# A change to a kernel

A Trainium2 kernel in raw Bass. Each change is traced through the code before it is run; then its result is given, and at the end why.

## The inputs

The reference program's inputs, by name, type and shape:

~~~text
x: float32 [64, 128, 128]
ctx_1024: float32 [64, 77, 128]
L0_attn_w_in: float32 [128, 128]
L0_attn_b_in: float32 [128]
L0_attn_conv_w: float32 [128, 128, 3]
L0_attn_conv_b: float32 [128]
L0_attn_A_log: float32 [128, 16]
L0_attn_D: float32 [128]
L0_attn_w_B: float32 [16, 128]
L0_attn_b_B: float32 [16]
L0_attn_w_C: float32 [16, 128]
L0_attn_b_C: float32 [16]
L0_attn_w_d1: float32 [8, 128]
L0_attn_b_d1: float32 [8]
L0_attn_w_d2: float32 [128, 8]
L0_attn_b_d2: float32 [128]
L0_attn_w_out: float32 [128, 128]
L0_attn_b_out: float32 [128]
L0_xattn_Wq: float32 [1024, 128]
L0_xattn_bq: float32 [1024]
L0_xattn_Wkv: float32 [2048, 128]
L0_xattn_bkv: float32 [2048]
L0_xattn_Wo: float32 [128, 1024]
L0_xattn_bo: float32 [128]
L0_ffn_w1: float32 [128, 512]
L0_ffn_b1: float32 [512]
L0_ffn_w2: float32 [512, 128]
L0_ffn_b2: float32 [128]
L1_attn_g1: float32 [128]
L1_attn_Wq: float32 [1024, 128]
L1_attn_Wkv: float32 [128, 128]
L1_attn_Wout: float32 [128, 1024]
L1_attn_g2: float32 [128]
L1_xattn_Wq: float32 [128, 128]
L1_xattn_bq: float32 [128]
L1_xattn_Wk: float32 [128, 128]
L1_xattn_bk: float32 [128]
L1_xattn_Wv: float32 [128, 128]
L1_xattn_bv: float32 [128]
L1_ffn_w1_w: float32 [512, 128]
L1_ffn_w1_s: float32 [512]
L1_ffn_w2_w: float32 [512, 128]
L1_ffn_w2_s: float32 [512]
L1_ffn_h1_w: float32 [512, 512]
L1_ffn_h1_s: float32 [512]
L1_ffn_h2_w: float32 [512, 512]
L1_ffn_h2_s: float32 [512]
L1_ffn_w3_w: float32 [128, 512]
L1_ffn_w3_s: float32 [128]
~~~

## The kernel

This version passes the check below. Parts that the changes do not touch are left out, as marked.

~~~python
from contextlib import ExitStack
import numpy as np
import concourse.bass as bass
from concourse import mybir
F32 = mybir.dt.float32
BF16 = mybir.dt.bfloat16
ALU = mybir.AluOpType
ACT = mybir.ActivationFunctionType
AX = mybir.AxisListType.X
BATCH, SEQ, C, CTX = 64, 128, 128, 77
TOK, CTOK = BATCH * SEQ, BATCH * CTX
EPS = 1e-5
STATES, RANK = 16, 8
HEADS, DH = 16, 64
PAIRS = HEADS // 2
# ... lines 16 to 22 left out
    def step(self, name):
        assert self.steps[self.turn] == name, (self.steps[self.turn], name)
        self.turn = (self.turn + 1) % len(self.steps)
        return self.sem, 1
    def at(self, name, r):
        return self.sem, len(self.steps) * r + self.steps.index(name) + 1
def begun(r):
    return not isinstance(r, int) or r >= 0
def at_columns(eng, first, n):
    return bass.ds(first if isinstance(first, int) else eng.snap(first), n)
def wait_all(eng, *marks):
    marks = [(sem, v if isinstance(v, int) else eng.snap(v)) for sem, v in marks]
    for sem, v in marks:
        eng.wait_ge(sem, v)
def drive(eng, groups, step):
    step(-1, 1, True, False, False)
    step(0, 0, True, True, False)
    step(1, 1, True, True, True)
    with eng.Fori(2, groups - 3, 2) as g:
        step(g, 0, True, True, True)
        step(g + 1, 1, True, True, True)
    step(groups - 2, 0, True, True, True)
    step(groups - 1, 1, False, True, True)
    step(groups, 0, False, False, True)
def ssm_phase(nc, S, W):
    NB = 4
    G = BATCH // NB
    N = NB * SEQ
    SLOTS = STATES
    xres = S["x"]
    with ExitStack() as ctx:
        def sb(name, shape, dt=F32):
            return ctx.enter_context(nc.sbuf_tensor("a_" + name, shape, dt))
        def ps(name, shape=(128, 512), dt=F32):
            return ctx.enter_context(nc.psum_tensor("a_" + name, list(shape), dt))
        def tr(name, steps):
            return Track(nc, ctx, "a_" + name, steps)
        xf = sb("xf", [128, 2, N])
        xt = sb("xt", [128, 2, N])
        xo = sb("xo", [128, 2, N])
# ... lines 63 to 82 left out
        t1 = sb("t1", [128, N])
        t2 = sb("t2", [128, N])
        t3 = sb("t3", [128, N])
        pb = [ps("pb0"), ps("pb1")]
        pc = [ps("pc0"), ps("pc1")]
        py = ps("py")
# ... lines 89 to 91 left out
        load = ctx.enter_context(nc.semaphore("a_load"))
# ... lines 93 to 95 left out
        vf = tr("vf", "sum sub ssum norm csum csub cssum cz clip silu gate relu delta")
        sf = tr("sf", "sq lnv rstd h conv csq clnv crstd e1 ln1 sg1 e2 ln2 sg2 bc hi absz ez lz mid")
        pef = tr("pef", "mean var h conv bc z")
# ... lines 99 to 113 left out
        def unit(g, p, k, lag, main, tail):
            if k >= lag:
                return (g, p, k - lag, SLOTS * g + k - lag) if main else None
            return (g - 1, 1 - p, k - lag + SLOTS, SLOTS * g + k - lag) if tail else None
# ... lines 118 to 414 left out
                            V.tensor_reduce(small[:, 0, :], b4(xf[:, 1 - p, :]), AX, ALU.add).then_inc(*vf.step("sum"))
# ... lines 416 to 436 left out
        def ps(name):
            return ctx.enter_context(nc.psum_tensor("p_" + name, [128, 512], F32))
# ... lines 439 to 443 left out
        made = Track(nc, ctx, "p_made", "wo ao xv f3")
# ... lines 445 to 447 left out
            def _(sp):
                sp.wait_ge(S["background"], 32)
# ... lines 450 to 470 left out
                V.tensor_scalar(cs3[:], S["center"], W["s3"], None, ALU.mult).then_inc(*vmade.step("cs3"))
# ... lines 472 to 484 left out
def cross_phase(nc, S, W):
    NB = 2
    G = BATCH // NB
    N = NB * SEQ
    NC = NB * CTX
    QH = 4
    SLOTS = NB * HEADS // QH
    xres = S["x"]
    with ExitStack() as ctx:
        def sb(name, shape, dt=F32):
            return ctx.enter_context(nc.sbuf_tensor("b_" + name, shape, dt))
        def ps(name):
            return ctx.enter_context(nc.psum_tensor("b_" + name, [128, 512], F32))
        def tr(name, steps):
            return Track(nc, ctx, "b_" + name, steps)
        xf = sb("xf", [128, 2, N])
        cf = sb("cf", [128, 2, NC])
        xt = sb("xt", [128, 2, N])
        xo = sb("xo", [128, 2, N])
        qt = sb("qt", [128, 2, PAIRS, N])
        kt = sb("kt", [128, 2, PAIRS, NB, 2, CTX])
        vv = sb("vv", [CTX, 2, NB, HEADS * DH])
        peak = sb("peak", [128, 4, QH])
        total = sb("total", [128, 4, QH])
        inv = sb("inv", [128, 4, QH])
        e = sb("e", [128, 4, QH * CTX])
        pn = sb("pn", [128, 2, QH * CTX])
        pt_sb = sb("pt_sb", [CTX, 2, QH * SEQ])
        attn = sb("attn", [128, 2, PAIRS, N])
        t2 = sb("t2", [128, N])
        t3 = sb("t3", [128, N])
        pscore = [ps("pscore0"), ps("pscore1")]
        ptr = [ps("ptr0"), ps("ptr1")]
        pattn = ps("pattn")
        pproj = [ps("pproj0"), ps("pproj1")]
        pout = ps("pout")
        load = ctx.enter_context(nc.semaphore("b_load"))
# ... lines 522 to 524 left out
        zeros = tr("zeros", "kt")
# ... lines 526 to 530 left out
        pes = tr("pes", "s")
        pet = tr("pet", "t")
        pea = tr("pea", "a")
# ... lines 534 to 539 left out
        peo = tr("peo", "out var")
        so = tr("so", "sq ln rstd")
        vo = tr("vo", "out")
# ... lines 543 to 546 left out
        def unit(g, p, k, lag, main, tail):
            if k >= lag:
                return (g, p, k - lag, SLOTS * g + k - lag) if main else None
            return (g - 1, 1 - p, k - lag + SLOTS, SLOTS * g + k - lag) if tail else None
        with nc.Block() as block:
# ... lines 552 to 578 left out
            def _(pool):
                gp = nc.gpsimd
                gp.memset(kt[:], 0.0).then_inc(*zeros.step("kt"))
                def step(g, p, front, main, tail):
                    for k in range(SLOTS):
                        if u := unit(g, p, k, 1, main, tail):
                            _, _, j, r = u
                            pool.wait_ge(*vsum.at("inv", r))
                            if begun(r - 2):
                                pool.wait_ge(*pet.at("t", r - 2))
                            gp.tensor_tensor(heads(pn[:, j % 2, :], CTX), heads(e[:, j % 4, :], CTX),
                                             over(inv[:, j % 4, :], CTX), ALU.mult).then_inc(*pnt.step("n"))
                drive(pool, G, step)
# ... lines 592 to 727 left out
            def _(dve):
                V = nc.vector
                def step(g, p, front, main, tail):
                    q = 1 - p
                    for k in range(SLOTS):
                        if u := unit(g, p, k, 4, main, tail):
                            gu, pu, j, r = u
# ... lines 735 to 746 left out
                        if u := unit(g, p, k, 0, main, tail):
                            _, _, j, r = u
                            dve.wait_ge(*pes.at("s", r))
                            scores = heads(pscore[j % 2][:, 0:QH * CTX], CTX)
# ... lines 751 to 770 left out
def gelu_phase(nc, S, W):
    NB = 4
    G = BATCH // NB
    N = NB * SEQ
# ... lines 775 to 777 left out
    with ExitStack() as ctx:
        def sb(name, shape, dt=F32):
            return ctx.enter_context(nc.sbuf_tensor("c_" + name, shape, dt))
        def ps(name):
            return ctx.enter_context(nc.psum_tensor("c_" + name, [128, 512], F32))
        def tr(name, steps):
            return Track(nc, ctx, "c_" + name, steps)
        xf = sb("xf", [128, 2, N])
        xt = sb("xt", [128, 2, N])
        xo = sb("xo", [128, 2, N])
# ... lines 788 to 795 left out
        t1 = sb("t1", [128, N])
        t2 = sb("t2", [128, N])
        t3 = sb("t3", [128, N])
# ... lines 799 to 802 left out
        load = ctx.enter_context(nc.semaphore("c_load"))
# ... lines 804 to 815 left out
        so = tr("so", "sq ln rstd")
        vo = tr("vo", "out")
# ... lines 818 to 820 left out
        peo = tr("peo", "center var")
        def unit(g, k, lag, main, tail):
            if k >= lag:
                return (g, k - lag, FC * g + k - lag) if main else None
            return (g - 1, k - lag + FC, FC * g + k - lag) if tail else None
# ... lines 826 to 837 left out
        with nc.Block() as block:
# ... lines 839 to 861 left out
            def _(pool):
                gp = nc.gpsimd
# ... lines 864 to 879 left out
            def _(pe):
                mm = nc.tensor.matmul
                def step(g, p, main, tail, late):
                    for k in range(FC):
# ... lines 884 to 898 left out
                        if u := unit(g, k, 3, main, tail):
                            gu, j, r = u
                            pu = p if k >= 3 else 1 - p
# ... lines 902 to 908 left out
            def _(act):
# ... lines 910 to 912 left out
                def step(g, p, main, tail, late):
                    for k in range(FC):
# ... lines 915 to 921 left out
                        if u := unit(g, k, 1, main, tail):
# ... lines 923 to 929 left out
                            A(gr[:, j % 2, :], left[:, j % 2, :], ACT.Gelu, bias=quarter[:]
                              ).then_inc(*knots.step("right"))
                        if late and k == 0:
                            act.wait_ge(*peo.at("center", g - 2))
                            A(t2[:], pc[:], ACT.Square).then_inc(*so.step("sq"))
                        if late and k == 2:
                            nc.scalar.preload_act_table_set("natural_log_exp_and_others")
                            act.wait_ge(*peo.at("var", g - 2))
                            A(t3[:], pv[:], ACT.Ln, bias=S["eps"]).then_inc(*so.step("ln"))
                            act.wait_ge(*so.at("ln", g - 2))
                            A(t3[:], t3[:], ACT.Exp, scale=-0.5).then_inc(*so.step("rstd"))
                            nc.scalar.preload_act_table_set("gelu_and_others")
                        if tail and k == 3:
                            act.wait_ge(*pe2.at("o", FC * g - 1))
                            A(ob[:], po[1 - p][:], ACT.Identity, bias=W["b2"]).then_inc(*sobias.step("o"))
                drive3(act, step)
            @block.vector
            def _(dve):
                V = nc.vector
                V.memset(quarter[:], 0.25).then_inc(*set_up.step("quarter"))
                def step(g, p, main, tail, late):
                    for k in range(FC):
                        if u := unit(g, k, 3, main, tail):
# ... lines 953 to 956 left out
                        if u := unit(g, k, 2, main, tail):
                            _, j, r = u
                            dve.wait_ge(*pdiff.at("d", r))
                            V.scalar_tensor_tensor(out=frac[:, j, :], in0=frac[:, j, :], scalar=4.0,
                                                   in1=gr[:, j % 2, :], op0=ALU.mult, op1=ALU.mult
                                                   ).then_inc(*vslope.step("t"))
                        if u := unit(g, k, 0, main, tail):
# ... lines 964 to 978 left out
                        if late and k == 3:
# ... lines 980 to 982 left out
                            V.tensor_tensor(xo[:, p, :], pc[:], t3[:], ALU.mult).then_inc(*vo.step("out"))
                        if tail and k == 3:
# ... lines 985 to 988 left out
                            if begun(g - 2):
                                dve.wait_ge(*peo.at("center", g - 2))
                            V.tensor_tensor(t1[:], ob[:], xt[:, 1 - p, :], ALU.add).then_inc(*vsum.step("s"))
                drive3(dve, step)
def causal_phase(nc, S, W):
# ... lines 994 to 1001 stand in the diff
    xres = S["x"]
# ... lines 1003 to 1010 stand in the diff
        xt = sb("xt", [128, 2, N])
        xo = sb("xo", [128, 2, N])
        xn = sb("xn", [128, N])
        u2 = sb("u2", [128, N])
# ... lines 1015 to 1043 stand in the diff
        pen = tr("pen", "n")
        sqt = tr("sqt", "sq")
        vmx = tr("vmx", "max")
# ... lines 1047 to 1063 stand in the diff
                return (g + 1, 1 - p, i, PIECES * (g + 1) + i) if front else None
            i += SLOTS
            if 0 <= i < PIECES:
                return (g, p, i, PIECES * g + i) if main else None
            return None
        with nc.Block() as block:
            @block.sync
            def _(sp):
                def step(g, p, front, main, tail):
                    q = 1 - p
                    if main:
                        here = at_columns(sp, g * N, N)
                        if begun(g - 1):
                            if begun(g - 2):
                                both = [(load_t, 16 * g), vo.at("sum", g - 2)]
                                wait_all(sp, *(both if p == 0 else reversed(both)))
                            else:
                                sp.wait_ge(load_t, 16 * g)
                        sp.dma_start(xt[:, p, :], xres[:, here]).then_inc(load_t, 16)
# ... lines 1083 to 1089 stand in the diff
                    if tail:
                        back = at_columns(sp, (g - 1) * N, N)
                        sp.wait_ge(*vo.at("out", g - 1))
                        sp.dma_start(xres[:, back], xo[:, q, :]).then_inc(store, 16)
# ... lines 1094 to 1106 stand in the diff
                            if begun(r - 1):
                                pe.wait_ge(*vmx.at("max", r - 1))
                            w = N if i == 0 else 2 * N
# ... lines 1110 to 1138 stand in the diff
                            gu, pu, i, r = u
                            if begun(r - 2):
                                pe.wait_ge(*vpt.at("unit", r - 2))
                            if i == 0:
                                op = mm(pq[k % 2][:, 0:N], W["ak"], xn[:], start=True, stop=True)
                            else:
                                for j in range(2):
                                    c = 2 * (i - 1) + j
# ... lines 1147 to 1188 stand in the diff
                A = nc.scalar.activation
                nc.scalar.preload_act_table_set("natural_log_exp_and_others")
                act.wait_ge(*made.at("shift", 0))
# ... lines 1192 to 1219 stand in the diff
                            gu, pu, i, r = u
                            w = N if i == 0 else 2 * N
                            act.wait_ge(*pep.at("p", r))
                            if begun(r - 2):
                                act.wait_ge(*pen.at("n", r - 2))
                            A(sq[:, k % 2, 0:w], pq[k % 2][:, 0:w], ACT.Square).then_inc(*sqt.step("sq"))
                        if u := piece(g, p, k, 1, front, main):
                            gu, pu, i, r = u
                            w = N if i == 0 else 2 * N
                            act.wait_ge(*vmx.at("max", r))
                            s = ln[:, (k - 1) % 2, 0:w]
# ... lines 1231 to 1250 stand in the diff
            @block.vector
# ... lines 1252 to 1262 stand in the diff
                        if u := piece(g, p, k, 2, front, main):
# ... lines 1264 to 1274 stand in the diff
                                                ).then_inc(*vpt.step("unit"))
                        if u := piece(g, p, k, 1, front, main):
                            gu, pu, i, r = u
                            w = N if i == 0 else 2 * N
                            low = 1e-24 if i == 0 else 1e-24 / 256
# ... lines 1280 to 1310 stand in the diff
                            V.tensor_tensor(t1[:], t1[:], xt[:, q, :], ALU.add).then_inc(*vo.step("sum"))
                        if tail and k == 7:
# ... lines 1313 to 1319 stand in the diff
    G = BATCH // NB
    N = NB * SEQ
    NC = NB * CTX
    xres = S["x"]
    with ExitStack() as ctx:
        def sb(name, shape, dt=F32):
            return ctx.enter_context(nc.sbuf_tensor("e_" + name, shape, dt))
        def ps(name):
            return ctx.enter_context(nc.psum_tensor("e_" + name, [128, 512], F32))
        def tr(name, steps):
            return Track(nc, ctx, "e_" + name, steps)
        xf = sb("xf", [128, 2, N])
        cf = sb("cf", [128, 2, NC])
        xt = sb("xt", [128, 2, N])
        xo = sb("xo", [128, 2, N])
        qt = sb("qt", [128, 2, N])
        kt = sb("kt", [128, 2, NC])
        vv = sb("vv", [CTX, 3 * 2, NB * 128])
        e = sb("e", [128, NC])
        pn = sb("pn", [128, NC])
        pt_sb = sb("pt_sb", [CTX, 2, N])
        small = sb("small", [128, 3, NB])
        t2 = sb("t2", [128, N])
        t3 = sb("t3", [128, N])
        pq = ps("pq")
# ... lines 1345 to 1350 left out
        load = ctx.enter_context(nc.semaphore("e_load"))
# ... lines 1352 to 1354 left out
        pef = tr("pef", "q k v")
        sf = tr("sf", "q k")
        vf = tr("vf", "v")
        pem = tr("pem", "s t")
        vm = tr("vm", "max sub sum inv")
        sm = tr("sm", "e p")
        gm = tr("gm", "n")
        peo = tr("peo", "out var")
        so = tr("so", "sq ln rstd")
        vo = tr("vo", "out")
        def heads(ap):
            return ap.rearrange("p (b k) -> p b k", b=NB)
        def over(ap):
            return ap.unsqueeze(2).to_broadcast([128, NB, CTX])
        with nc.Block() as block:
            @block.sync
            def _(sp):
                def step(g, p, front, main, tail):
                    q = 1 - p
                    if main:
                        here = at_columns(sp, g * N, N)
                        if begun(g - 1):
                            sp.wait_ge(*peo.at("out", g - 1))
# ... lines 1378 to 1441 left out
            def _(pool):
                def step(g, p, front, main, tail):
                    if main:
                        pool.wait_ge(*vm.at("inv", g))
                        if begun(g - 1):
                            pool.wait_ge(*pem.at("t", g - 1))
                        nc.gpsimd.tensor_tensor(heads(pn[:]), heads(e[:]), over(small[:, 2, :]), ALU.mult
                                                ).then_inc(*gm.step("n"))
                drive(pool, G, step)
# ... lines 1451 to 1477 left out
            def _(dve):
                V = nc.vector
                def step(g, p, front, main, tail):
                    q = 1 - p
                    if main:
                        dve.wait_ge(*pem.at("s", g))
                        scores = heads(psc[:, 0:NC])
# ... lines 1485 to 1490 left out
                        V.tensor_reduce(small[:, 1, :], heads(e[:]), AX, ALU.add).then_inc(*vm.step("sum"))
# ... lines 1492 to 1503 left out
def ffn_phase(nc, S, W):
    NB = 4
    G = BATCH // NB
    N = NB * SEQ
    SLOTS = 2 * FC
    xres = S["x"]
    with ExitStack() as ctx:
        def sb(name, shape, dt=F32):
            return ctx.enter_context(nc.sbuf_tensor("f_" + name, shape, dt))
        def ps(name):
            return ctx.enter_context(nc.psum_tensor("f_" + name, [128, 512], F32))
        def tr(name, steps):
            return Track(nc, ctx, "f_" + name, steps)
        xf = sb("xf", [128, 2, N])
        xt = sb("xt", [128, 2, N])
        xo = sb("xo", [128, 2, N])
# ... lines 1520 to 1523 left out
        t2 = sb("t2", [128, N])
        t3 = sb("t3", [128, N])
# ... lines 1526 to 1531 left out
        load = ctx.enter_context(nc.semaphore("f_load"))
        load_t = ctx.enter_context(nc.semaphore("f_load_t"))
        store = ctx.enter_context(nc.semaphore("f_store"))
        pef = tr("pef", "ab")
        sf = tr("sf", "tanh")
        vf = tr("vf", "half prod")
        pem = tr("pem", "h")
        sm = tr("sm", "gelu")
        peo = tr("peo", "out var")
        so = tr("so", "sq ln rstd")
        vo = tr("vo", "out")
        with nc.Block() as block:
# ... lines 1544 to 1608 left out
            def _(act):
                A = nc.scalar.activation
                nc.scalar.preload_act_table_set("gelu_and_others")
                def step(g, p, front, main, tail):
                    for k in range(SLOTS):
# ... lines 1614 to 1618 left out
                        if main:
# ... lines 1620 to 1624 left out
                            dst, scale = (hb, W["t1"]) if k < FC else (hc, W["t2"])
# ... lines 1626 to 1671 left out
        made = Track(nc, ctx, "s_made", "p")
        vmade = Track(nc, ctx, "s_vmade", "sel eps bz neg wd cw cb")
        amade = Track(nc, ctx, "s_amade", "a")
        W = S["W"]
        with nc.Block() as block:
            @block.sync
            def _(sp):
                sp.dma_start(S["consts"][:], A["consts"]).then_inc(loaded, 16)
                sp.dma_start(S["wa"][:], A["wa"]).then_inc(loaded, 16)
                sp.dma_start(eye[:], A["eye"]).then_inc(loaded, 16)
                sp.dma_start(d1[:], A["w_d1"]).then_inc(loaded, 16)
                sp.dma_start(d2[:], A["w_d2"]).then_inc(loaded, 16)
                sp.dma_start(bd1[:], A["b_d1"]).then_inc(loaded, 16)
                sp.dma_start(wo[:], A["w_out"]).then_inc(loaded, 16)
                sp.dma_start(S["x"][:], A["x"]).then_inc(loaded, 16)
                sp.dma_start(S["ctx"][:], A["ctx"]).then_inc(S["background"], 16)
                sp.dma_start(S["wb"][:], A["wb"]).then_inc(S["background"], 16)
                sp.wait_ge(loaded, 128)
            @block.tensor
            def _(pe):
                pe.wait_ge(loaded, 128)
                nc.tensor.matmul(pd[:, 0:128], d1[:], d2[:], start=True, stop=True)
                nc.tensor.matmul(pd[:, 128:129], d2[:], bd1[:], start=True, stop=True)
                nc.tensor.matmul(po[:, 0:128], wo[:], S["center"][:], start=True, stop=True)
                nc.tensor.matmul(po[:, 128:129], S["center"][:], W["b_out"], start=True, stop=True
                                 ).then_inc(*made.step("p"))
            @block.scalar
            def _(act):
                act.wait_ge(loaded, 128)
                nc.scalar.activation(S["neg_a"][:], W["A_log"], ACT.Exp).then_inc(*amade.step("a"))
            @block.vector
            def _(dve):
                V = nc.vector
                dve.wait_ge(loaded, 128)
                V.tensor_copy(S["sel"][:], eye[:].unsqueeze(2).to_broadcast([96, 32, 128])).then_inc(*vmade.step("sel"))
                V.memset(S["eps_t"][:], EPS).then_inc(*vmade.step("eps"))
                dve.wait_ge(*made.at("p", 0))
                V.tensor_tensor(S["b_delta"], pd[:, 128:129], W["b_d2"], ALU.add).then_inc(*vmade.step("bz"))
                dve.wait_ge(*amade.at("a", 0))
                V.tensor_scalar(S["neg_a"][:], S["neg_a"][:], -1.0, None, ALU.mult).then_inc(*vmade.step("neg"))
                V.tensor_copy(S["w_delta"][:], pd[:, 0:128]).then_inc(*vmade.step("wd"))
                V.tensor_copy(S["cw_out"][:], po[:, 0:128]).then_inc(*vmade.step("cw"))
                V.tensor_copy(S["c_bout"], po[:, 128:129]).then_inc(*vmade.step("cb"))
                dve.wait_ge(*vmade.at("cb", 0))
# ... lines 1716 to 1720 left out
            def _(sp):
                sp.wait_ge(S["background"], 32)
                sp.dma_start(out, S["x"][:]).then_inc(stored, 16)
                sp.wait_ge(stored, 16)
# ... lines 1725 to 1734 left out
    at, out = 0, {}
# ... lines 1736 to 1740 left out
    ctx = ExitStack()
    with ctx:
        def sb(name, shape, dt=F32):
            return ctx.enter_context(nc.sbuf_tensor(name, shape, dt))
        S, W = {}, {}
# ... lines 1746 to 1748 left out
        S["ctx"] = sb("ctx", [128, CTOK])
# ... lines 1750 to 1785 left out
    I = {k: _np.asarray(v) for k, v in inputs.items()}
# ... lines 1787 to 1816 left out
    center = one - f(1 / 128)
# ... lines 1818 to 1825 left out
    given, A = {}, {}
# ... lines 1827 to 1829 left out
        A[name] = nc.dram_tensor("in_" + name, a.shape, _mybir.dt.from_np(a.dtype), kind="ExternalInput").ap()
# ... lines 1831 to 1834 left out
~~~

## The check

Each version is built for the chip and then run in the instruction-level simulator with its race detector on. The run must end, and the outputs must be finite and agree with the reference within bounds. A version can fail by a data race, a semaphore race, a deadlock, NaN or inf, wrong values, a read of memory that it has not written, or a refusal by the build. The simulator fills memory that was never written with NaN and refuses most reads of bytes that still belong to an earlier tile. The race detector takes semaphore waits and drains, with what follows from them, as order. Queue order serves between TensorE's matmuls and transposes, except in the row-tile case below; on another engine it does not order a compute instruction's write after an earlier compute instruction's read, whatever the distance. It also counts as data races, when nothing orders them, two engines on one PSUM bank and 32-partition quadrant, reads included; two matmuls from different row tiles of one tiling mode into one bank and quadrant; and two Pool instructions in which different Q7 cores both read or both write the same 16 partitions, the cores being counted from each operand's start partition. A wait on an engine's compute instruction covers its earlier compute instructions. Most reads of SBUF or PSUM bytes last written under another tensor's name are refused, padding included.

## Change 1, to the kernel above

~~~diff
--- before.py
+++ after.py
@@ -994,8 +994,9 @@
     NB = 2
     G = BATCH // NB
     N = NB * SEQ
-    QH = 4
-    SLOTS = NB * HEADS // QH
+    SLOTS = 8
+    UNITS = SLOTS // 2
+    QP = PAIRS // 2
     PIECES = 1 + PAIRS // 2
     LAG0 = 2
     SHIFT = 30
@@ -1003,8 +1004,8 @@
     with ExitStack() as ctx:
         def sb(name, shape, dt=F32):
             return ctx.enter_context(nc.sbuf_tensor("d_" + name, shape, dt))
-        def ps(name):
-            return ctx.enter_context(nc.psum_tensor("d_" + name, [128, 512], F32))
+        def ps(name, width=512):
+            return ctx.enter_context(nc.psum_tensor("d_" + name, [128, width], F32))
         def tr(name, steps):
             return Track(nc, ctx, "d_" + name, steps)
         xf = sb("xf", [128, 2, N])
@@ -1015,29 +1016,29 @@
         u3 = sb("u3", [128, N])
         sq = sb("sq", [128, 2, 2 * N])
         ln = sb("ln", [128, 2, 2 * N])
-        kn = sb("kn", [128, 2, 2, N])
+        kn = sb("kn", [128, 2, N])
         qn = sb("qn", [128, 2, PAIRS, N])
-        vx = sb("vx", [128, 2, NB, 3 * DH])
-        mask = sb("mask", [128, QH, SEQ], BF16)
-        ident = sb("ident", [128, 128], BF16)
+        vv = sb("vv", [128, 2, NB, DH])
+        ones = sb("ones", [128, DH])
+        keep = sb("keep", [128, SEQ])
         shift = sb("shift", [128, 1])
-        pr = sb("pr", [128, 2, QH * SEQ])
-        den = sb("den", [128, 2, 2 * SEQ])
+        pr = sb("pr", [128, 2, 2, QP * SEQ])
+        den = sb("den", [128, QP * SEQ])
         attn = sb("attn", [128, 2, PAIRS, N])
         t1 = sb("t1", [128, N])
         t2 = sb("t2", [128, N])
         t3 = sb("t3", [128, N])
-        pscore = [ps("pscore0"), ps("pscore1")]
+        pscore = ps("pscore", 1024)
         pattn = ps("pattn")
+        pden = ps("pden")
         pq = [ps("pq0"), ps("pq1")]
         pn = ps("pn")
-        pl = ps("pl")
-        pout = ps("pout")
+        pm = ps("pm")
         load = ctx.enter_context(nc.semaphore("d_load"))
         load_t = ctx.enter_context(nc.semaphore("d_load_t"))
         store = ctx.enter_context(nc.semaphore("d_store"))
-        made = tr("made", "ones zeros mask ident shift")
-        pef = tr("pef", "center var v")
+        made = tr("made", "ones shift keep")
+        pef = tr("pef", "var v")
         sf = tr("sf", "sq ln rstd")
         vf = tr("vf", "xn v")
         pep = tr("pep", "p")
@@ -1047,17 +1048,18 @@
         spt = tr("spt", "ln rstd")
         vpt = tr("vpt", "unit")
         pes = tr("pes", "s")
-        ext = tr("ext", "e")
+        ext = tr("ext", "e0 e1")
+        gmt = tr("gmt", "m0 m1")
         pea = tr("pea", "a")
-        sdt = tr("sdt", "lo hi inv")
-        vat = tr("vat", "lo hi")
+        sdt = tr("sdt", "ln inv")
+        vat = tr("vat", "n")
         peo = tr("peo", "out var center var2")
         so = tr("so", "sq ln rstd sq2 ln2 rstd2")
         vo = tr("vo", "norm sum out")
-        def unit(g, p, k, lag, main, tail):
-            if k >= lag:
-                return (g, p, k - lag, SLOTS * g + k - lag) if main else None
-            return (g - 1, 1 - p, k - lag + SLOTS, SLOTS * g + k - lag) if tail else None
+        def unit(g, p, j, lag, main, tail):
+            if j >= lag:
+                return (g, p, j - lag, UNITS * g + j - lag) if main else None
+            return (g - 1, 1 - p, j - lag + UNITS, UNITS * g + j - lag) if tail else None
         def piece(g, p, k, lag, front, main):
             i = k - LAG0 - lag
             if 0 <= i < PIECES:
@@ -1083,7 +1085,7 @@
                     if front and not (isinstance(g, int) and g + 2 >= G):
                         ahead = at_columns(sp, (g + 2) * N, N)
                         if begun(g):
-                            wait_all(sp, (load, 16 * g + 32), pef.at("center", g))
+                            wait_all(sp, (load, 16 * g + 32), vf.at("xn", g))
                         else:
                             sp.wait_ge(load, 16)
                         sp.dma_start(xf[:, p, :], xres[:, ahead]).then_inc(load, 16)
@@ -1094,13 +1096,60 @@
                 sp.dma_start(xf[:, 0, :], xres[:, 0:N]).then_inc(load, 16)
                 drive(sp, G, step)
                 sp.wait_ge(store, 16 * G)
+            @block.gpsimd
+            def _(pool):
+                gp = nc.gpsimd
+                gp.memset(ones[:], 1.0).then_inc(*made.step("ones"))
+                gp.memset(shift[:], 0.5 * SHIFT * float(np.log(2.0))).then_inc(*made.step("shift"))
+                gp.memset(keep[:], 1.0).then_inc(*made.step("keep"))
+                pool.wait_ge(*made.at("keep", 0))
+                def step(g, p, front, main, tail):
+                    for j in range(UNITS):
+                        if main:
+                            r = UNITS * g + j
+                            for odd in range(2):
+                                pool.wait_ge(*ext.at(f"e{odd}", r))
+                                pool.wait_ge(*made.at("keep", 0))
+                                half = pr[:, j % 2, odd, :].rearrange("p (i t) -> p i t", i=QP)
+                                gp.affine_select(out=half, in_=half, pattern=[[0, QP], [1, SEQ]],
+                                                 compare_op=ALU.is_ge, fill=0.0, base=0, channel_multiplier=-1
+                                                 ).then_inc(*gmt.step(f"m{odd}"))
+                drive(pool, G, step)
             @block.tensor
             def _(pe):
                 mm = nc.tensor.matmul
                 pe.wait_ge(*made.at("shift", 0))
+                def scores(g, p, j, r):
+                    b, hh = j // 2, j % 2
+                    if begun(r - 1):
+                        pe.wait_ge(*ext.at("e1", r - 1))
+                    pe.wait_ge(*vpt.at("unit", PIECES * g + 2 + 2 * hh))
+                    for odd in range(2):
+                        half = slice(64 * odd, 64 * odd + 64)
+                        op = mm(pscore[:, 512 * odd:512 * (odd + 1)].rearrange("p (i t) -> p i t", i=QP),
+                                kn[half, p, SEQ * b:SEQ * (b + 1)],
+                                qn[half, p, QP * hh:QP * (hh + 1), SEQ * b:SEQ * (b + 1)], start=True, stop=True)
+                    op.then_inc(*pes.step("s"))
+                def weighted(g, p, j, r):
+                    b = j // 2
+                    pe.wait_ge(*gmt.at("m1", r))
+                    if begun(r - 1):
+                        pe.wait_ge(*vat.at("n", r - 1))
+                    if j == 0:
+                        pe.wait_ge(*vf.at("v", g))
+                    for bank, w in ((pattn, vv[:, p, b, :]), (pden, ones[:])):
+                        for odd in range(2):
+                            op = mm(bank[64 * odd:64 * odd + 64, :], w, pr[:, j % 2, odd, :], start=True, stop=True,
+                                    skip_group_check=True)
+                    op.then_inc(*pea.step("a"))
                 def step(g, p, front, main, tail):
                     q = 1 - p
                     for k in range(SLOTS):
+                        if k % 2 == 0:
+                            if u := unit(g, p, k // 2, 0, main, tail):
+                                scores(*u)
+                            if u := unit(g, p, k // 2, 1, main, tail):
+                                weighted(*u)
                         if u := piece(g, p, k, 1, front, main):
                             gu, pu, i, r = u
                             pe.wait_ge(*sqt.at("sq", r))
@@ -1110,29 +1159,12 @@
                             mm(pn[:, 0:w], S["pair"], sq[:, (k - 1) % 2, 0:w], start=True, stop=True
                                ).then_inc(*pen.step("n"))
                         if front and k == 0:
-                            pe.wait_ge(load, 16 * g + 32)
+                            pe.wait_ge(*sf.at("sq", g + 1))
+                            if begun(g - 2):
+                                pe.wait_ge(*so.at("ln2", g - 2))
                             if begun(g):
                                 pe.wait_ge(*vf.at("v", g))
-                            mm(pl[:, 0:N], S["center"], xf[:, q, :], start=True, stop=True).then_inc(*pef.step("center"))
-                        if u := unit(g, p, k, 2, main, tail):
-                            gu, pu, j, r = u
-                            b = j // 4
-                            pe.wait_ge(*ext.at("e", r))
-                            if begun(r - 1):
-                                pe.wait_ge(*vat.at("hi", r - 1))
-                            if j == 0:
-                                pe.wait_ge(*vf.at("v", gu))
-                            for odd in range(2):
-                                w = vx[:, pu, b, DH:3 * DH] if odd == 0 else vx[:, pu, b, 0:2 * DH]
-                                half = slice(2 * SEQ * odd, 2 * SEQ * (odd + 1))
-                                op = mm(pattn[:, half], w, pr[:, j % 2, half], start=True, stop=True)
-                            op.then_inc(*pea.step("a"))
-                        if tail and k == 6:
-                            pe.wait_ge(*vo.at("sum", g - 1))
-                            mm(pout[:, 0:N], S["center"], t1[:], start=True, stop=True).then_inc(*peo.step("center"))
-                        if tail and k == 7:
-                            pe.wait_ge(*so.at("sq2", g - 1))
-                            mm(pout[:, N:2 * N], S["mean"], t2[:], start=True, stop=True).then_inc(*peo.step("var2"))
+                            mm(pm[:, N:2 * N], S["mean"], u2[:], start=True, stop=True).then_inc(*pef.step("var"))
                         if front and k == 2:
                             pe.wait_ge(*vf.at("xn", g + 1))
                         if u := piece(g, p, k, 0, front, main):
@@ -1147,42 +1179,33 @@
                                     op = mm(pq[k % 2][:, N * j:N * (j + 1)], W["aq"][:, 128 * c:128 * (c + 1)], xn[:],
                                             start=True, stop=True)
                             op.then_inc(*pep.step("p"))
-                        if front and k == 3:
+                        if front and k == 2:
                             for b in range(NB):
-                                op = mm(pl[:, DH * b:DH * (b + 1)], xn[:, SEQ * b:SEQ * (b + 1)], W["av"],
-                                        start=True, stop=True)
+                                op = mm(pm[:, N + DH * b:N + DH * (b + 1)], xn[:, SEQ * b:SEQ * (b + 1)], W["av"],
+                                        start=True, stop=True, skip_group_check=True)
                             op.then_inc(*pef.step("v"))
-                        if u := unit(g, p, k, 0, main, tail):
-                            gu, pu, j, r = u
-                            b, c = j // 4, j % 4
-                            if begun(r - 2):
-                                pe.wait_ge(*ext.at("e", r - 2))
-                            pe.wait_ge(*vpt.at("unit", PIECES * gu + 1 + c))
-                            bank = pscore[j % 2]
-                            mm(bank[:], ident[:], mask[:].rearrange("p h t -> p (h t)"), start=True, stop=False,
-                               skip_group_check=True)
-                            for odd in range(2):
-                                op = mm(bank[:, 2 * SEQ * odd:2 * SEQ * (odd + 1)].rearrange("p (i t) -> p i t", i=2),
-                                        kn[:, pu, odd, SEQ * b:SEQ * (b + 1)],
-                                        qn[:, pu, 2 * c:2 * c + 2, SEQ * b:SEQ * (b + 1)],
-                                        start=False, stop=True, skip_group_check=True)
-                            op.then_inc(*pes.step("s"))
-                        if front and k == 0:
-                            pe.wait_ge(*sf.at("sq", g + 1))
-                            mm(pl[:, N:2 * N], S["mean"], u2[:], start=True, stop=True).then_inc(*pef.step("var"))
-                        if tail and 2 <= k <= 3:
-                            if k == 2:
-                                pe.wait_ge(*vat.at("hi", SLOTS * g - 1))
-                                if begun(g - 2):
-                                    pe.wait_ge(*vo.at("out", g - 2))
-                            for i in range(4 * k - 8, 4 * k - 4):
-                                op = mm(pout[:, 0:N], W["ao"][:, 128 * i:128 * (i + 1)], attn[:, q, i, :],
-                                        start=i == 0, stop=i == PAIRS - 1)
-                            if k == 3:
-                                op.then_inc(*peo.step("out"))
+                        if tail and k == 2:
+                            pe.wait_ge(*vat.at("n", UNITS * g - 1))
+                            if begun(g - 2):
+                                pe.wait_ge(*vo.at("out", g - 2))
+                            for i in range(PAIRS):
+                                op = mm(pm[:, 0:N], W["ao"][:, 128 * i:128 * (i + 1)], attn[:, q, i, :],
+                                        start=i == 0, stop=i == PAIRS - 1, skip_group_check=True)
+                            op.then_inc(*peo.step("out"))
                         if tail and k == 4:
                             pe.wait_ge(*so.at("sq", g - 1))
-                            mm(pout[:, N:2 * N], S["mean"], t2[:], start=True, stop=True).then_inc(*peo.step("var"))
+                            if front:
+                                pe.wait_ge(*vf.at("v", g + 1))
+                            mm(pm[:, N:2 * N], S["mean"], t2[:], start=True, stop=True, skip_group_check=True
+                               ).then_inc(*peo.step("var"))
+                        if tail and k == 6:
+                            pe.wait_ge(*vo.at("sum", g - 1))
+                            mm(pm[:, 0:N], S["center"], t1[:], start=True, stop=True, skip_group_check=True
+                               ).then_inc(*peo.step("center"))
+                        if tail and k == 7:
+                            pe.wait_ge(*so.at("sq2", g - 1))
+                            mm(pm[:, N:2 * N], S["mean"], t2[:], start=True, stop=True, skip_group_check=True
+                               ).then_inc(*peo.step("var2"))
                 drive(pe, G, step)
             @block.scalar
             def _(act):
@@ -1192,28 +1215,31 @@
                 def step(g, p, front, main, tail):
                     q = 1 - p
                     for k in range(SLOTS):
-                        if u := unit(g, p, k, 1, main, tail):
-                            _, _, j, r = u
-                            act.wait_ge(*pes.at("s", r))
-                            if begun(r - 2):
-                                act.wait_ge(*pea.at("a", r - 2))
-                            A(pr[:, j % 2, :], pscore[j % 2][:], ACT.Exp, scale=16.0).then_inc(*ext.step("e"))
-                        if u := unit(g, p, k, 2, main, tail):
-                            _, _, j, r = u
-                            act.wait_ge(*pea.at("a", r))
-                            if begun(r - 2):
-                                act.wait_ge(*vat.at("hi", r - 2))
-                            d = den[:, j % 2, :]
-                            A(d[0:64, :], pattn[64:128, 0:2 * SEQ], ACT.Ln).then_inc(*sdt.step("lo"))
-                            A(d[64:128, :], pattn[0:64, 2 * SEQ:4 * SEQ], ACT.Ln).then_inc(*sdt.step("hi"))
-                            act.wait_ge(*sdt.at("hi", r))
-                            A(d, d, ACT.Exp, scale=-1.0).then_inc(*sdt.step("inv"))
                         if front and k == 0:
-                            act.wait_ge(*pef.at("center", g + 1))
-                            A(u2[:], pl[:, 0:N], ACT.Square).then_inc(*sf.step("sq"))
-                        if front and k == 1:
+                            act.wait_ge(load, 16 * g + 32)
+                            if begun(g):
+                                act.wait_ge(*pef.at("var", g))
+                            A(u2[:], xf[:, q, :], ACT.Square).then_inc(*sf.step("sq"))
+                        if k % 2 == 0:
+                            if u := unit(g, p, k // 2, 0, main, tail):
+                                _, _, j, r = u
+                                act.wait_ge(*pes.at("s", r))
+                                if begun(r - 2):
+                                    act.wait_ge(*pea.at("a", r - 2))
+                                for odd in range(2):
+                                    A(pr[:, j % 2, odd, :], pscore[:, 512 * odd:512 * (odd + 1)], ACT.Exp, scale=16.0
+                                      ).then_inc(*ext.step(f"e{odd}"))
+                            if u := unit(g, p, k // 2, 1, main, tail):
+                                _, _, j, r = u
+                                act.wait_ge(*pea.at("a", r))
+                                if begun(r - 1):
+                                    act.wait_ge(*vat.at("n", r - 1))
+                                A(den[:], pden[:], ACT.Ln).then_inc(*sdt.step("ln"))
+                                act.wait_ge(*sdt.at("ln", r))
+                                A(den[:], den[:], ACT.Exp, scale=-1.0).then_inc(*sdt.step("inv"))
+                        if front and k == 0:
                             act.wait_ge(*pef.at("var", g + 1))
-                            A(u3[:], pl[:, N:2 * N], ACT.Ln, bias=S["eps"]).then_inc(*sf.step("ln"))
+                            A(u3[:], pm[:, N:2 * N], ACT.Ln, bias=S["eps"]).then_inc(*sf.step("ln"))
                             act.wait_ge(*sf.at("ln", g + 1))
                             A(u3[:], u3[:], ACT.Exp, scale=-0.5).then_inc(*sf.step("rstd"))
                         if u := piece(g, p, k, 0, front, main):
@@ -1231,20 +1257,20 @@
                             A(s, s, ACT.Ln, scale=float(2 ** SHIFT)).then_inc(*spt.step("ln"))
                             act.wait_ge(*spt.at("ln", r))
                             A(s, s, ACT.Exp, scale=-0.5, bias=shift[:]).then_inc(*spt.step("rstd"))
+                        if tail and k == 3:
+                            act.wait_ge(*peo.at("out", g - 1))
+                            A(t2[:], pm[:, 0:N], ACT.Square).then_inc(*so.step("sq"))
                         if tail and k == 5:
                             act.wait_ge(*peo.at("var", g - 1))
-                            A(t3[:], pout[:, N:2 * N], ACT.Ln, bias=S["eps"]).then_inc(*so.step("ln"))
+                            A(t3[:], pm[:, N:2 * N], ACT.Ln, bias=S["eps"]).then_inc(*so.step("ln"))
                             act.wait_ge(*so.at("ln", g - 1))
                             A(t3[:], t3[:], ACT.Exp, scale=-0.5).then_inc(*so.step("rstd"))
-                        if tail and k == 3:
-                            act.wait_ge(*peo.at("out", g - 1))
-                            A(t2[:], pout[:, 0:N], ACT.Square).then_inc(*so.step("sq"))
                         if tail and k == 6:
                             act.wait_ge(*peo.at("center", g - 1))
-                            A(t2[:], pout[:, 0:N], ACT.Square).then_inc(*so.step("sq2"))
+                            A(t2[:], pm[:, 0:N], ACT.Square).then_inc(*so.step("sq2"))
                         if tail and k == 7:
                             act.wait_ge(*peo.at("var2", g - 1))
-                            A(t3[:], pout[:, N:2 * N], ACT.Ln, bias=S["eps"]).then_inc(*so.step("ln2"))
+                            A(t3[:], pm[:, N:2 * N], ACT.Ln, bias=S["eps"]).then_inc(*so.step("ln2"))
                             act.wait_ge(*so.at("ln2", g - 1))
                             A(t3[:], t3[:], ACT.Exp, scale=-0.5).then_inc(*so.step("rstd2"))
                 drive(act, G, step)
@@ -1252,11 +1278,6 @@
             def _(dve):
                 V = nc.vector
                 SC = V.scalar_tensor_tensor
-                V.memset(vx[:], 1.0).then_inc(*made.step("ones"))
-                V.memset(kn[:], 0.0).then_inc(*made.step("zeros"))
-                V.tensor_copy(mask[:], S["mask"].unsqueeze(1).to_broadcast([128, QH, SEQ])).then_inc(*made.step("mask"))
-                V.tensor_copy(ident[:], S["ident"]).then_inc(*made.step("ident"))
-                V.memset(shift[:], 0.5 * SHIFT * float(np.log(2.0))).then_inc(*made.step("shift"))
                 def step(g, p, front, main, tail):
                     q = 1 - p
                     for k in range(SLOTS):
@@ -1264,11 +1285,8 @@
                             gu, pu, i, r = u
                             dve.wait_ge(*spt.at("rstd", r))
                             if i == 0:
-                                for half in range(2):
-                                    a = 64 * half
-                                    op = V.tensor_tensor(kn[a:a + 64, pu, half, :], pq[(k - 2) % 2][a:a + 64, 0:N],
-                                                         ln[a:a + 64, (k - 2) % 2, 0:N], ALU.mult)
-                                op.then_inc(*vpt.step("unit"))
+                                V.tensor_tensor(kn[:, pu, :], pq[(k - 2) % 2][:, 0:N], ln[:, (k - 2) % 2, 0:N],
+                                                ALU.mult).then_inc(*vpt.step("unit"))
                             else:
                                 V.tensor_tensor(qn[:, pu, 2 * (i - 1):2 * i, :].rearrange("p i t -> p (i t)"),
                                                 pq[(k - 2) % 2][:], ln[:, (k - 2) % 2, :], ALU.mult
@@ -1280,31 +1298,30 @@
                             dve.wait_ge(*pen.at("n", r))
                             V.tensor_scalar(ln[:, (k - 1) % 2, 0:w], pn[:, 0:w], low, None, ALU.max
                                             ).then_inc(*vmx.step("max"))
-                        if u := unit(g, p, k, 2, main, tail):
-                            gu, pu, j, r = u
-                            b, c = j // 4, j % 4
-                            dve.wait_ge(*sdt.at("inv", r))
-                            for odd, name in enumerate(("lo", "hi")):
-                                a = 64 * odd
-                                V.tensor_tensor(attn[a:a + 64, pu, 2 * c:2 * c + 2, SEQ * b:SEQ * (b + 1)],
-                                                pattn[a:a + 64, 2 * SEQ * odd:2 * SEQ * (odd + 1)].rearrange("p (i t) -> p i t", i=2),
-                                                den[a:a + 64, j % 2, :].rearrange("p (i t) -> p i t", i=2), ALU.mult
-                                                ).then_inc(*vat.step(name))
                         if front and k == 1:
                             dve.wait_ge(*sf.at("rstd", g + 1))
                             if begun(g):
                                 dve.wait_ge(*pep.at("p", PIECES * (g + 1) - 1))
-                            SC(out=xn[:], in0=pl[:, 0:N], scalar=W["g1"], in1=u3[:], op0=ALU.mult, op1=ALU.mult
+                            SC(out=xn[:], in0=xf[:, q, :], scalar=W["g1"], in1=u3[:], op0=ALU.mult, op1=ALU.mult
                                ).then_inc(*vf.step("xn"))
-                        if front and k == 4:
+                        if k % 2 == 1:
+                            if u := unit(g, p, k // 2, 1, main, tail):
+                                gu, pu, j, r = u
+                                b, hh = j // 2, j % 2
+                                dve.wait_ge(*sdt.at("inv", r))
+                                V.tensor_tensor(attn[:, pu, QP * hh:QP * (hh + 1), SEQ * b:SEQ * (b + 1)],
+                                                pattn[:].rearrange("p (i t) -> p i t", i=QP),
+                                                den[:].rearrange("p (i t) -> p i t", i=QP), ALU.mult
+                                                ).then_inc(*vat.step("n"))
+                        if front and k == 3:
                             dve.wait_ge(*pef.at("v", g + 1))
                             if begun(g - 1):
-                                dve.wait_ge(*pea.at("a", SLOTS * g - 1))
-                            V.tensor_copy(vx[:, q, :, DH:2 * DH], pl[:, 0:NB * DH].rearrange("p (b d) -> p b d", b=NB)
+                                dve.wait_ge(*pea.at("a", UNITS * g - 1))
+                            V.tensor_copy(vv[:, q, :, :], pm[:, N:N + NB * DH].rearrange("p (b d) -> p b d", b=NB)
                                           ).then_inc(*vf.step("v"))
                         if tail and k == 5:
                             dve.wait_ge(*so.at("rstd", g - 1))
-                            SC(out=t1[:], in0=pout[:, 0:N], scalar=W["g2"], in1=t3[:], op0=ALU.mult, op1=ALU.mult
+                            SC(out=t1[:], in0=pm[:, 0:N], scalar=W["g2"], in1=t3[:], op0=ALU.mult, op1=ALU.mult
                                ).then_inc(*vo.step("norm"))
                             dve.wait_ge(*vo.at("norm", g - 1))
                             dve.wait_ge(load_t, 16 * g)
@@ -1313,7 +1330,7 @@
                             dve.wait_ge(*so.at("rstd2", g - 1))
                             if begun(g - 2):
                                 dve.wait_ge(store, 16 * g - 16)
-                            V.tensor_tensor(xo[:, q, :], pout[:, 0:N], t3[:], ALU.mult).then_inc(*vo.step("out"))
+                            V.tensor_tensor(xo[:, q, :], pm[:, 0:N], t3[:], ALU.mult).then_inc(*vo.step("out"))
                 drive(dve, G, step)
 def single_phase(nc, S, W):
     NB = 4
~~~

### Trace

1. Hunks in order.
- Constants: `SLOTS = 8`, `UNITS = 4`, `QP = 4`; `PIECES = 5`, `N = 256`.
- `ps` takes a width.
- Buffers: `kn` [128,2,N], new `vv`, `ones`, `keep`; `pr` [128,2,2,512]; `den` [128,512]; PSUM `pscore` (1024 wide), `pattn`, `pden`, `pq0/1`, `pn`, and one `pm` replacing `pl` and `pout`; `made` and `pef` shortened.
- Tracks: `ext` e0/e1, new `gmt`, `sdt` ln/inv, `vat` n; `unit` counts in `UNITS`.
- SP: the `xf` reload waits on `vf.at("xn", g)`.
- New Pool block (memsets, `affine_select` on `pr`); PE `scores` and `weighted`.
- PE: the front centre matmul is removed; var, v, out, var, center, var2 all write `pm`.
- ACT: Square reads `xf`; Exp per half; Ln/Exp on `pden`; tail reads `pm`.
- DVE: memsets removed; `kn` in one op; `xn` from `xf`; `attn` in one op; `vv` copy from `pm`; tail reads `pm`.

2. PSUM space: `pscore` 4096 B = 2 banks, plus `pattn`, `pden`, `pq0`, `pq1`, `pn`, `pm` = 8 banks of 8. It fits exactly. `pm` is [128,512] fp32 = 2048 B, one bank, so columns 0:256 and 256:512 share that bank on all four quadrants.

3. Operands. `scores` writes 512 columns per matmul, one bank each. Odd 0 uses partitions 0:64 and writes bank 0; odd 1 uses 64:128 and writes bank 1, so the two row tiles never share a bank. `weighted` writes `bank[0:64]` and `bank[64:128]` with K=128: column tiles on different quadrants. `affine_select` touches SBUF only, with input and output both from partition 0, so each core keeps its own partitions.

4. `made`: ones=1, shift=2, keep=3. PE and ACT wait for `made.at("shift", 0)` = 2, which covers `ones` as an earlier Pool instruction. `keep` is never read. `kn`, `vv`, `den` and `pr` are each written in full under their names before the first read; `kn[:, pu, :]` is piece i=0, covered by the `vpt` wait 5g+2 or 5g+4.

5. Does `scores` wait for the right pieces? For hh=0 it needs pairs 0..3 = pieces 1,2, and waits r=5g+2. For hh=1 it needs pairs 4..7 = pieces 3,4, and waits 5g+4. With lag 2, DVE handles i = k−4: front i=0..3 at k=4..7, and i=4 at k=0 of the next step (−4+8=4). PE asks for 5g+4 at k=2. DVE produces it at k=0 after `spt rstd` of piece 4, made at k=7 of the previous step. No cycle arises.

6. The `pr` chain for r=0,1,2: ACT Exp waits `pes s r` and `pea a r−2`; Pool waits `ext e0/e1 r`; PE `weighted` waits `gmt m1 r`, which covers m0. `pea a(r−2)` follows `gmt m1(r−2)`, so Pool's in-place use of the slot is done. `scores(r)` waits `ext e1(r−1)` before overwriting `pscore`. `pattn`/`pden`: `weighted(r)` waits `vat n(r−1)`, which follows `sdt inv(r−1)` and so `ln(r−1)`. Closed by those waits.

7. Is `xf[:, p]` free at the reload? `vf xn(g)` follows `sf rstd(g)` on ACT, which covers the earlier Square of `xf`. `u2` is rewritten after `pef var g`. Both close.

8. Bank `pm`, first trips. Step −1 (front only): PE var at k=0, ACT Ln reads, DVE xn at k=1 after `rstd`, PE v at k=2 after `vf xn`, DVE copy at k=3 after `pef v`. Step 0: the var matmul waits `vf.at("v", 0)`. Both steps form one chain.

9. Step g=1 (front and tail), k=2 and 3. PE issues the v matmuls into `pm[:, 256:384]` (`pef v`, group 2), then eight out matmuls into `pm[:, 0:256]` (`peo out`, group 0). Those wait only `vat.at("n", UNITS * g - 1)` = n(3); the `vo out` wait is skipped since g−2 = −1. DVE at k=3 runs `V.tensor_copy(vv[:, q, :, :], pm[:, N:N + NB * DH]...)` after `pef.at("v", 2)` and `pea.at("a", 3)`. Does either order the copy against the out matmuls? `pef v` fires on the v matmul, issued before them. `pea a(3)` is `weighted` at k=0. The earlier k=3 DVE waits are `pen n` of piece r=5 (PE places piece lag 1 with i=0 at k=3) and `sdt inv(4)`. `pen n(5)` is a PE matmul issued at k=3, after the out matmuls. DVE piece lag 1 at k=3 has i = 3−2−1 = 0, front true, so it waits `pen.at("n", 10)` for group 2 (r = 5·2+0, correcting r=5 above). That matmul comes after the out group in PE order, and a wait on an engine's compute instruction covers its earlier compute instructions. The copy is ordered after the PE writes.

10. The same k=3, ACT against DVE. ACT runs `A(t2[:], pm[:, 0:N], ACT.Square)` after `peo out 0`, and before it, at k=3, piece lag 0 Square (`pep p 11`) and piece lag 1 Ln/Exp, which wait `vmx max 10`. That mark is the DVE max at k=3, earlier than the `vv` copy in DVE order, so the Square is not ordered after the copy. Is the copy after the Square? DVE's waits up to the copy: `pen n 10`, `sdt inv(4)` (ACT at k=2), `pef v`, `pea a`. Piece lag 2 at k=3 gives i = −1, then 7, which is none. `pen n 10` follows `sqt sq 10`, ACT at k=2. None reaches `so sq 0`. ACT reads columns 0:256 and DVE reads columns 256:384 of one bank, all quadrants, with no order either way. The Trainium skill, PSUM — Partial Sum Buffer, states that ScalarE-read with VectorE-read on one bank and quadrant collides even at disjoint columns, and the check counts it. In the old code these reads were in separate banks, `pl` and `pout`. This is a race on every front-and-tail step, first at g=1.

11. A second `pm` hazard, step g=2, k=0. The var matmul waits `so ln2(0)`, `vf v(2)` and `sf sq 3`. DVE's `vo out(0)` read of `pm[:, 0:N]` is at k=7 of step 1, after the k=3 copy. Before it, `scores(8)` waits `vpt` 12, DVE at k=6. `weighted(7)` waits `vat n(6)`, DVE at k=7, which precedes `out` there. The var write is therefore unordered against that read as well.

12. Values: the centring of `xf` is dropped, so `xn` is correct only if the preceding phase leaves zero-mean rows. The printed gelu line `V.tensor_tensor(xo..., pc[:], t3[:], ALU.mult)` suggests that it does; the deciding lines are left out. The mask keeps t − partition ≥ 0, causal for keys on partitions. Each `start=True` clears bits only, and the out group's eight matmuls have no other start between them.

13. Last steps: step 31 runs main and tail, step 32 tail only, with `weighted(127)` at k=0, `vat n(127)` at k=1 and out at k=2. The counts match.

14. Weighing: no printed line points to a refusal or a deadlock, though 64-column outputs with `skip_group_check` and `affine_select` carry a small build risk. The ACT/DVE conflict on `pm` at step 1, k=3 is structural on every schedule and comes first, with the step 2 PE/DVE conflict next. The forecast is a data race.

Verdict before the run: it fails with a data race (chance of passing: 4 in 100).

### Result

The version failed with a data race.

~~~text
PsumBankConflict: PSUM bank conflict (core 0): Activation READ(d_pm) and the earlier DVE READ(d_pm) both use PSUM bank 7, partitions 0-31, and nothing orders them: the earlier instruction is DVE instruction #2642 and engine Activation is only synchronized with DVE instructions through #2640.
Prior Instruction I-10781 : DVE TensorCopy wait:S[d_pea]>=4 out=[dt.float32@d_vv_set:[[256, 128], [1, 128]]] in=[dt.float32@d_pm_set+256:[[512, 128], [1, 128]]]  update:S[d_vf]++1
Current Instruction I-10137 : ACT Activation wait:S[d_peo]>=1 out=[dt.float32@d_t2_set:[[256, 128], [1, 256]]] in=[dt.float32@d_pm_set:[[512, 128], [1, 256]], 0, 1, 0] func=ActivationFunctionType.Square  update:S[d_so]++1
~~~

## Trying a fix

Step 10 found this: DVE #2642 is the `vv` copy, `pea` ≥ 4 being its `pea a(3)`; Activation, ordered only through #2640, runs `so sq(0)`. The repair here is to order these reads, and step 11's `pm` write after `vo out(g - 2)`.

~~~diff
--- before.py
+++ after.py
@@ -1162,5 +1162,5 @@
                             pe.wait_ge(*sf.at("sq", g + 1))
                             if begun(g - 2):
-                                pe.wait_ge(*so.at("ln2", g - 2))
+                                pe.wait_ge(*vo.at("out", g - 2))
                             if begun(g):
                                 pe.wait_ge(*vf.at("v", g))
@@ -1318,4 +1318,6 @@
                             if begun(g - 1):
                                 dve.wait_ge(*pea.at("a", UNITS * g - 1))
+                            if tail:
+                                dve.wait_ge(*so.at("sq", g - 1))
                             V.tensor_copy(vv[:, q, :, :], pm[:, N:N + NB * DH].rearrange("p (b d) -> p b d", b=NB)
                                           ).then_inc(*vf.step("v"))
~~~

The copy now follows the Square, which needs only the DVE maximum issued before that copy, so no cycle arises. The front variance matmul now follows `vo out(g - 2)`, which itself follows `ln2`; its DVE read needs only PE work of the previous step. Every `pm` access then forms one chain, and no count or space changes. What remains is a value fault hidden behind the race, since centring of `xf` was dropped. Chance of passing: 87 in 100.

The patched version passed the check.

The run confirms that the two waits together pass; neither was tested alone, and the patched version was not run on a chip. The patch cures the fault, giving up the overlap of the copy with the Square. The forecast's "needs only the DVE maximum" is false: the Square also waits for `peo` out. So is "needs only PE work": `vo` out waits for ACT's `rstd2` and, where `begun(g - 2)` holds, for `store`. No value fault remained.

## Why change 1 failed

The rule is in the message and in the Trainium skill, PSUM — Partial Sum Buffer: two engines on one bank and quadrant collide, reads and disjoint columns included; so does a matmul write against a DVE read. Where such accesses overlap in time on a chip, the run can end with status 1004, and colliding reads mostly return wrong data; this was not run. Before the change, `pl` and `pout` kept these front and tail accesses in separate banks.

The trace in hindsight. Step 10 decided it, naming the reported pair. One number was false: step 9's "`pen n` of piece r=5" is r = 5·2+0 = 10, corrected within the step. Step 11 recounts correctly, but no run reported its fault.

The build doubt of step 14 is settled, since the kernel was built and simulated. Step 12's guess at zero-mean rows rested on left-out lines; the patched version still computes `xn` from `xf` without centring and agrees with the reference within bounds. The `affine_select` mask passed the same comparison.

To carry over. When two PSUM tensors are merged into column ranges of one bank, list every PE, ACT and DVE access to that bank slot by slot, across the step boundary too. Each pair on different engines that shares a 32-partition quadrant must be ordered by waits or drains, read against read included.
